# A change to a kernel

A Trainium2 kernel in Tile. Each change is traced through the code before it is run; then its result is given, and at the end why.

## The inputs

From the reference program:

~~~python
kernel_name = 'mk_adj_resnorm_d2_adj_256_fabafa'
def setup_inputs(seed: int = 0):
    np.random.seed(seed)
    _w = jnp.asarray
    def _rec_inputs():
        import jax
        import jax.numpy as jnp
        _gk = jax.random.key(seed)
        x = -0.0002928 + 1 * jax.random.normal(jax.random.fold_in(_gk, 1), (16, 1024, 256), jnp.float32)
        _a = jax.random.bernoulli(jax.random.fold_in(_gk, 2), 0.03125, (1024, 1024))
        _a = jnp.logical_or(_a, jnp.swapaxes(_a, -1, -2))
        _a = jnp.logical_or(_a, jnp.eye(1024, dtype=bool))
        _af = _a.astype(jnp.float32)
        _af = _af * jax.random.uniform(jax.random.fold_in(_gk, 3), (1024, 1024), jnp.float32, 0.05, 5.06092)
        adj = _af
        return x, adj
    x, adj = _rec_inputs()
    def _L0_gnn_setup():
        import jax, jax.numpy as jnp
        import numpy as np
        HEADS = 4
        key = jax.random.key(seed)
        k1, k2, k3 = jax.random.split(key, 3)
        B, N, C = (16, 1024, 256)
        x = jax.random.normal(k1, (B, N, C), dtype=jnp.float32)
        para = jnp.ones((1, C, 32, 32), dtype=jnp.float32)
        adj = jax.random.normal(k2, (N, N), dtype=jnp.float32)
        kv_w = jax.random.normal(k3, (C, 2 * C), dtype=jnp.float32) * 0.02
        return {'x': x, 'para': para, 'adj': adj, 'kv_w': kv_w}
    _L0_gnn_all = _L0_gnn_setup()
    _L0_gnn_in = {k: v for k, v in _L0_gnn_all.items() if k in ('para', 'kv_w', )}
    del _L0_gnn_all
    def _L1_gnn_setup():
        import jax, jax.numpy as jnp
        import numpy as np
        EPS = 1e-05
        def _batchnorm(x, gamma, beta):
            mu = jnp.mean(x, axis=0)
            var = jnp.var(x, axis=0)
            return (x - mu) * jax.lax.rsqrt(var + EPS) * gamma + beta
        key = jax.random.key(seed)
        ks = jax.random.split(key, 4)
        b, n, d, h, o = (32, 2048, 256, 512, 256)
        features = jax.random.normal(ks[0], (b, n, d), dtype=jnp.float32)
        A = jax.random.uniform(ks[1], (n, n), dtype=jnp.float32)
        lim1 = float(np.sqrt(6.0 / (d + h)))
        W1 = jax.random.uniform(ks[2], (h, d), minval=-lim1, maxval=lim1, dtype=jnp.float32)
        b1 = jnp.zeros((h,), jnp.float32)
        lim2 = float(np.sqrt(6.0 / (h + o)))
        W2 = jax.random.uniform(ks[3], (o, h), minval=-lim2, maxval=lim2, dtype=jnp.float32)
        b2 = jnp.zeros((o,), jnp.float32)
        g1 = jnp.ones((h,), jnp.float32)
        be1 = jnp.zeros((h,), jnp.float32)
        g2 = jnp.ones((o,), jnp.float32)
        be2 = jnp.zeros((o,), jnp.float32)
        return {'features': features, 'A': A, 'W1': W1, 'b1': b1, 'g1': g1, 'be1': be1, 'W2': W2, 'b2': b2, 'g2': g2, 'be2': be2}
    _L1_gnn_all = _L1_gnn_setup()
    _L1_gnn_in = {k: v for k, v in _L1_gnn_all.items() if k in ('W1', 'b1', 'g1', 'be1', 'W2', 'b2', 'g2', 'be2', )}
    del _L1_gnn_all
    return {
        "x": x,
        "adj": adj,
        "L0_gnn_para": _L0_gnn_in["para"],
        "L0_gnn_kv_w": _L0_gnn_in["kv_w"],
        "L1_gnn_W1": _L1_gnn_in["W1"],
        "L1_gnn_b1": _L1_gnn_in["b1"],
        "L1_gnn_g1": _L1_gnn_in["g1"],
        "L1_gnn_be1": _L1_gnn_in["be1"],
        "L1_gnn_W2": _L1_gnn_in["W2"],
        "L1_gnn_b2": _L1_gnn_in["b2"],
        "L1_gnn_g2": _L1_gnn_in["g2"],
        "L1_gnn_be2": _L1_gnn_in["be2"],
    }
~~~

## The kernel

This version passes the check below. Parts that the changes do not touch are left out, as marked.

~~~python
from contextlib import ExitStack
import numpy as np
import concourse.bass as bass
import concourse.tile as tile
from concourse import mybir
from concourse.masks import make_identity
from concourse._compat import with_exitstack
F32 = mybir.dt.float32
I32 = mybir.dt.int32
AF = mybir.ActivationFunctionType
ALU = mybir.AluOpType
AX = mybir.AxisListType
# ... lines 13 to 35 left out
):
    nc = tc.nc
    B, N, C = x.shape
    H = 4
    D = C // H
    NCH = N // P
# ... lines 42 to 50 left out
    ps_o = ctx.enter_context(tc.tile_pool(name="g_ps_o", bufs=2, space=PSUM))
# ... lines 52 to 56 left out
        return ps_o.tile([P, D], F32, tag="o", name=name)
# ... lines 58 to 107 left out
    ):
# ... lines 109 to 120 left out
        def prologue(b):
# ... lines 122 to 124 left out
            def step(f, *a):
                steps.append((f, a))
# ... lines 127 to 132 left out
            def transpose_x(c, half):
                pt = tile_t(f"pxT_{b}_{c}_{half}")
# ... lines 135 to 149 left out
            def weights(n):
                w = wgp.tile([P, N], F32, tag="wg", name=f"wg_{b}_{n}")
# ... lines 152 to 157 left out
            def graph_mm(c, part):
                if part == 0:
                    s["pg"] = tile_s(f"pg_{b}_{c}")
# ... lines 161 to 176 left out
            def keys(kc):
                if kc == 0:
                    s["kT"] = qkv.tile([P, CC, N], F32, tag="kT", name=f"kT_{b}")
                ps = tile_s(f"pk_{b}_{kc}")
# ... lines 181 to 188 left out
            def values(pair):
                if pair == 0:
                    s["v"] = qkv.tile([P, NCH, C], F32, tag="v", name=f"v_{b}")
                pt = tile_t(f"pv_{b}_{pair}")
# ... lines 193 to 238 left out
        def transpose_p(i):
            p = A[i]["p"]
            pT = ptp.tile([P, NCH, P], F32, tag="pT", name=f"pT_{i}")
            for half in range(2):
                pt = tile_t(f"ppT_{i}_{half}")
# ... lines 244 to 293 left out
    def transpose_weights(src, dst, rows, colsn, pool):
        t = pool.tile([P, rows // P, colsn], F32, name=f"wl_{rows}")
        nc.sync.dma_start(t, src.rearrange("(r p) c -> p r c", p=P))
        for c in range(colsn // P):
            pt = tile_t(f"pw_{rows}_{c}")
# ... lines 299 to 309 left out
    ):
# ... lines 311 to 337 left out
        for m in range(NCH):
            for half in range(2):
                pt = tile_t(f"pah_{m}_{half}")
# ... lines 341 to 348 left out
        def aggregate(b):
# ... lines 350 to 352 left out
            for c in range(CC):
                ps = tile_s(f"pagg_{b}_{c}")
# ... lines 355 to 363 left out
        def linear1(b):
            t = agg.pop(b)
            ht = hp.tile([P, HC, N], F32, tag="h", name=f"hw_{b}")
            for k in range(HC):
                ps = tile_s(f"ph_{b}_{k}")
# ... lines 369 to 395 left out
    with tc.tile_pool(name="g_o2p", bufs=1) as o2p:
# ... lines 397 to 399 left out
        with tc.tile_pool(name="g_hl", bufs=3) as hl:
            mv1, sg1 = batchnorm_coeffs(bn1_st, cols["g1"], HC, "bn1")
            for b in range(B):
# ... lines 403 to 412 left out
                for c in range(CC):
                    ps = tile_s(f"po2_{b}_{c}")
# ... lines 415 to 429 left out
        with tc.tile_pool(name="g_fin", bufs=4) as fin:
            mv2, sg2 = batchnorm_coeffs(bn2_st, cols["g2"], CC, "bn2")
            for b in range(B):
# ... lines 433 to 440 left out
                for pair in range(NCH // 2):
                    pt = tile_t(f"pf_{b}_{pair}")
# ... lines 443 to 471 left out
):
    nc = tc.nc
    B, N, C = x.shape
    H = 4
    D = C // H
    NCH = N // P
# ... lines 478 to 608 left out
    xp = ctx.enter_context(tc.tile_pool(name="xp", bufs=3))
# ... lines 610 to 622 left out
    ):
# ... lines 624 to 645 left out
        def prologue(b):
# ... lines 647 to 649 left out
            def step(f, *a):
                steps.append((f, a))
# ... lines 652 to 663 left out
            def transpose_x(c, half):
                if c == 0 and half == 0:
                    s["xT"] = xTp.tile([P, CC, N], F32, tag="xT", name=f"xT_{b}")
                pt = tile_t(f"pxT_{b}_{c}_{half}")
# ... lines 668 to 682 left out
            def weights_abs(n):
                w = wgp.tile([P, N], F32, tag="wg", name=f"wg_{b}_{n}")
# ... lines 685 to 694 left out
            def graph_mm(c, n):
                if n == 0:
                    s["pg"] = tile_s(f"pg_{b}_{c}")
# ... lines 698 to 727 left out
            def keys(kc, half):
                if kc == 0 and half == 0:
                    s["kT"] = qkv.tile([P, CC, N], F32, tag="kT", name=f"kT_{b}")
                ps = tile_t(f"pk_{b}_{kc}_{half}")
# ... lines 732 to 738 left out
            def values(pair):
                if pair == 0:
                    s["v"] = qkv.tile([P, NCH, C], F32, tag="v", name=f"v_{b}")
                pt = tile_t(f"pv_{b}_{pair}")
# ... lines 743 to 751 left out
            for i in range(2 * CC):
                first.append((transpose_x, (i // 2, i % 2) if b else (i % 2, i // 2)))
# ... lines 754 to 765 left out
            for n in range(NCH):
                side.append((weights_abs, (n,)))
                side.append((weights_tanh, (n,)))
                if n:
                    side.append((weights_adj, (n - 1,)))
            side.append((weights_adj, (NCH - 1,)))
            return first, steps, side
        PAIRS = H // 2
# ... lines 774 to 795 left out
        def outputs(i):
            b, pr, qh, m = units[i]
            s, p = st[b], A.pop(i)
            if m == 0:
                G[b, pr, qh] = {
                    "po": [tile_o(f"po_{i}_{kh}") for kh in range(2)],
# ... lines 802 to 814 left out
            elif m == 1:
# ... lines 816 to 820 left out
                g["oT"] = op.tile([P, HALF], F32, tag="oT", name=f"oT_{k}")
                nc.scalar.copy(g["oT"], g["po"][0])
                nc.vector.tensor_add(g["oT"], g["po"][1], g["oT"])
        def normalise(b, pr):
            k = b * PAIRS + pr
            last = k == B * PAIRS - 1
            den = tile_s("den_last")[:, H0] if last else tile_t(f"den_{k}")
# ... lines 828 to 837 left out
            for qh in range(2):
                col = small.tile([P, 4, 2], F32, tag="dcol", name=f"dcol_{k}_{qh}")
# ... lines 840 to 871 left out
        def run(fs, k):
            for f, a in fs[:k]:
                f(*a)
            del fs[:k]
# ... lines 876 to 880 left out
        def load_weights():
# ... lines 882 to 897 left out
            for pair in range(HC // 2):
                pt = tile_t(f"pw2_{pair}")
                for j in range(2):
                    k = 2 * pair + j
                    for r in range(CC):
                        nc.tensor.transpose(
                            pt[:, j * C + r * P : j * C + (r + 1) * P],
                            wl["w2"][:, r, k * P : (k + 1) * P], ident,
                        )
                nc.vector.tensor_copy(
                    wl["w2T"][:, 2 * pair : 2 * pair + 2, :].rearrange("p k c -> p (k c)"), pt
                )
        def adjacency_diagonal():
            for n in range(NCH):
                nc.vector.scalar_tensor_tensor(
                    scr, adj_s[:, n, n * P : (n + 1) * P], 1.0, ident,
                    op0=ALU.mult, op1=ALU.mult, accum_out=diag[:, n : n + 1],
                )
        def adjacency_rows(n):
            nc.vector.tensor_reduce(rows[:, n : n + 1], adj_s[:, n, :], AX.X, ALU.add)
        def transpose_adjacency(m, half):
            if half == 0:
                aht[m] = wgp.tile([P, N], F32, tag="wg", name=f"ahT_{m}")
            pt = tile_t(f"pah_{m}_{half}")
            for j in range(4):
                nc.tensor.transpose(
                    pt[:, j * P : (j + 1) * P], adj_s[:, 4 * half + j, m * P : (m + 1) * P], ident
                )
            nc.scalar.activation(
                aht[m][:, half * HALF : (half + 1) * HALF], pt, AF.Identity,
                accum_out=colh[:, half, m : m + 1],
            )
        def degrees():
            nc.vector.tensor_add(deg, colh[:, 0], colh[:, 1])
            nc.vector.tensor_add(deg, deg, rows)
            nc.vector.tensor_sub(deg, deg, diag)
            nc.vector.tensor_scalar(deg, deg, 1.0, None, ALU.add)
            rsqrt(dinv, deg, 0.0)
            nc.sync.dma_start(dinv_d.rearrange("o (n p) -> p (o n)", p=P), dinv)
            aht["row"] = crp.tile([P, N], F32, tag="crow", name="dinv_row")
            nc.sync.dma_start(aht["row"], dinv_d[0].partition_broadcast(P))
        def add_identity():
            for m in range(NCH):
                blk = aht[m][:, m * P : (m + 1) * P]
                nc.gpsimd.tensor_tensor(blk, blk, ident, ALU.add)
        def scale_adjacency(m):
            nc.vector.scalar_tensor_tensor(
                aht[m], aht[m], dinv[:, m : m + 1], aht["row"], op0=ALU.mult, op1=ALU.mult
            )
        def adjacency_sums(i):
            if i == 0:
                aht["T"] = adjp.tile([P, 4, NCH // 2, HALF], F32, tag="adj", name="aT")
            lo, hi = aht[i], aht[i + NCH // 2]
            right_sums(
                nc.vector, [aht["T"][:, q, i, :] for q in range(4)],
                lo[:, H0], lo[:, H1], hi[:, H0], hi[:, H1],
            )
        x1l = {}
        def load_x1l(b):
            x1l[b] = xp.tile([P, NCH, C], F32, tag="x", name=f"x1l_{b}")
            nc.sync.dma_start(x1l[b], x1_d[b])
        agg = {}
        def aggregate_first(m):
            if m == 0:
                agg[0] = xTp.tile([P, CC, N], F32, tag="xT", name="agg_0")
                agg["ps"] = [[tile(f"pagg_{i}") for i in range(2)] for tile in (tile_o, tile_t)]
            for c in (1, 0):
                for half, hs in enumerate((H0, H1)):
                    nc.tensor.matmul(
                        agg["ps"][c][half], x1l[0][:, m, c * P : (c + 1) * P], aht[m][:, hs],
                        start=(m == 0), stop=(m == NCH - 1),
                    )
            if m == NCH - 1:
                for c in (1, 0):
                    for half, hs in enumerate((H0, H1)):
                        nc.scalar.copy(agg[0][:, c, hs], agg["ps"][c][half])
        BURST = 2
        bursts = [range(i, i + BURST) for i in range(0, len(units), BURST)]
        PERB = PER // BURST
        with tc.manual_schedule(engines={mybir.EngineType.PE, mybir.EngineType.Activation, mybir.EngineType.DVE}):
# ... lines 978 to 994 stand in the diff
                    outputs(i)
                b, pr, qh, m = units[bursts[j][-1]]
                if m == NCH - 1 and qh == 1:
                    sums.append((normalise, (b, pr)))
                    for q in range(2):
                        full.append((residual, (b, pr, q)))
# ... lines 1001 to 1020 stand in the diff
                12: [(adjacency_rows, (6,))],
                13: [(adjacency_rows, (7,))],
                15: [(adjacency_diagonal, ())],
            }
            for j in range(len(bursts)):
                b, u = j // PERB, j % PERB
                for i in bursts[j]:
                    scores(i)
                if u == 0:
                    steps, side = next_steps, next_side
                    next_first, next_steps, next_side = [], [], []
                if j:
                    back(j - 1)
                if u == 5 and b + 2 < B:
                    load_x(b + 2)
                    next_first, next_steps, next_side = prologue(b + 2)
# ... lines 1037 to 1050 stand in the diff
                            run(steps, 1)
                            run(side, 2)
                        if i == 1:
                            run(sums, 1)
                        if i in (2, 3, 5):
                            run(full, 1)
                    run(side, 99)
                    run(full, 1)
                elif u == 4:
                    run(late, 1)
                    keys_last = steps[:1] if b else []
                    del steps[: len(keys_last)]
                    for n in range(NCH):
                        run(steps, 1)
                        if n == 3:
                            run(late, 1)
                    run(keys_last, 1)
                elif u == 8:
                    run(next_first, 3)
                    for n in range(NCH):
                        run(steps, 1)
                        if n == 3:
                            run(next_first, 2)
                    run(sums, 1)
                elif u > 8:
                    run(next_side, 2 - u % 2)
                if b == B - 2:
                    run(before_last.get(u, []), 9)
                if b == B - 1:
                    run(last.get(u, []), 9)
            j = len(bursts)
# ... lines 1082 to 1088 stand in the diff
                elif m == 4:
                    adjacency_sums(3)
                aggregate_first(m)
                if m == 1:
                    run(sums, 1)
                if m == 4:
                    run(full, 2)
            late.clear()
            x_last = st.pop(B - 1)["x"]
            last_statistics, last_apply = layernorm_steps(x_last, f"l0_{B - 1}")
            last_statistics()
    attention_psum.close()
    w1T, w2T = wl["w1T"], wl["w2T"]
    def batchnorm(stats, gamma, beta, k, name):
        mv = const.tile([P, k, 2], F32, name=f"{name}_mv")
        sg = const.tile([P, k], F32, name=f"{name}_sg")
        sh = const.tile([P, k], F32, name=f"{name}_sh")
        def coefficients(j):
            g, s = sg[:, j : j + 1], sh[:, j : j + 1]
            nc.vector.bn_aggr(mv[:, j, :], stats[:, j].rearrange("p a s -> p (a s)"))
            rsqrt(g, mv[:, j, 1:2], EPS)
            nc.gpsimd.tensor_tensor(g, g, gamma[:, j : j + 1], ALU.mult)
            nc.gpsimd.tensor_tensor(s, mv[:, j, 0:1], g, ALU.mult)
            nc.gpsimd.tensor_tensor(s, beta[:, j : j + 1], s, ALU.subtract)
        return coefficients, sg, sh
    manual = ExitStack()
    manual.enter_context(
        tc.manual_schedule(
            engines={mybir.EngineType.PE, mybir.EngineType.Activation, mybir.EngineType.DVE}
        )
    )
    with (
        tc.tile_pool(name="ps8", bufs=8, space=PSUM) as ps8,
        tc.tile_pool(name="strt", bufs=1) as strt,
        tc.tile_pool(name="strs", bufs=2) as strs,
        tc.tile_pool(name="aggp", bufs=1) as aggp,
        tc.tile_pool(name="hp", bufs=2) as hp,
    ):
        def bank(name):
            return ps8.tile([P, HALF], F32, tag="bank", name=name)
        def temps(k):
            return lambda key, name: strt.tile([P, HALF], F32, tag=f"{key}{k}", name=f"{key}_{name}")
        bn1_st = strt.tile([P, HC, 2 * B, 6], F32, name="bn1_st")
        wS = strt.tile([P, 4, C], F32, name="wS")
        F0, F1 = slice(0, C), slice(C, FH)
        left_sums(
            nc.gpsimd, [wS[:, i, :] for i in range(4)],
            w1T[:, 0, F0], w1T[:, 1, F0], w1T[:, 0, F1], w1T[:, 1, F1],
        )
        x1S = {}
        def x1_sums(b):
            x1S[b] = strs.tile([P, 4, NCH // 2, P], F32, tag="x1S", name=f"x1S_{b}")
            xt = x1l[b]
            left_sums(
                nc.gpsimd, [x1S[b][:, i] for i in range(4)],
                xt[:, M0, C0], xt[:, M1, C0], xt[:, M0, C1], xt[:, M1, C1],
            )
        def aggregate(b):
            pool, tag = (aggp, "agg") if b % 2 else (xTp, "xT")
            t = agg[b] = pool.tile([P, CC, N], F32, tag=tag, name=f"agg_{b}")
            xt, S, aT = x1l[b], x1S[b], aht["T"]
            def mm(k, ps, start):
                for i in range(NCH // 2):
                    lo, hi = aht[i], aht[i + NCH // 2]
                    left, right = {
                        1: (xt[:, i, C0], lo[:, H0]),
                        2: (xt[:, i + NCH // 2, C0], hi[:, H0]),
                        3: (S[:, 3, i, :], hi[:, H1]),
                        4: (xt[:, i + NCH // 2, C1], aT[:, 3, i, :]),
                        5: (S[:, 0, i, :], aT[:, 0, i, :]),
                        6: (S[:, 1, i, :], aT[:, 1, i, :]),
                        7: (S[:, 2, i, :], aT[:, 2, i, :]),
                    }[k]
                    nc.tensor.matmul(
                        ps, left, right, start=(start and i == 0), stop=(i == NCH // 2 - 1),
                        skip_group_check=True,
                    )
            out = (t[:, 0, H0], t[:, 0, H1], t[:, 1, H0], t[:, 1, H1])
            return products(f"agg{b}", bank, out, mm, temps("a"), None)
        def linear1(b):
            t = agg.pop(b)
            ht = hp.tile([P, HC, N], F32, tag="h", name=f"hw_{b}")
            tT = strs.tile([P, 4, HALF], F32, tag="tT", name=f"tT_{b}")
            right_sums(
                nc.vector, [tT[:, i, :] for i in range(4)],
                t[:, 0, H0], t[:, 0, H1], t[:, 1, H0], t[:, 1, H1],
            )
            steps = []
            for g in range(2):
                up, low = g, 2 + g
                def mm(k, ps, start, g=g):
                    f0 = slice(g * P, (g + 1) * P)
                    f1 = slice(C + g * P, C + (g + 1) * P)
                    left, right = {
                        1: (w1T[:, 0, f0], t[:, 0, H0]),
                        2: (w1T[:, 1, f0], t[:, 1, H0]),
                        3: (wS[:, 3, f0], t[:, 1, H1]),
                        4: (w1T[:, 1, f1], tT[:, 3, :]),
                        5: (wS[:, 0, f0], tT[:, 0, :]),
                        6: (wS[:, 1, f0], tT[:, 1, :]),
                        7: (wS[:, 2, f0], tT[:, 2, :]),
                    }[k]
                    nc.tensor.matmul(ps, left, right, start=start, stop=True, skip_group_check=True)
                places = ((up, H0, 0), (up, H1, 1), (low, H0, 0), (low, H1, 1))
                out = [ht[:, k, hs] for k, hs, _ in places]
                bias = (cols["b1"][:, up : up + 1], cols["b1"][:, low : low + 1])
                steps += products(f"h{b}_{g}", bank, out, mm, temps("h"), bias)
                def stats(places=places, out=out):
                    for (k, _, half), o in zip(places, out):
                        nc.vector.bn_stats(bn1_st[:, k, 2 * b + half, :], o)
                steps.append(stats)
            steps.append(lambda: nc.gpsimd.dma_start(h_d[b], ht))
            return steps
        top = const.tile([P, 2], F32, name="top")
        def denominators_range():
            nc.vector.tensor_reduce(top[:, 0:1], r_all, AX.XYZ, ALU.max)
            nc.vector.tensor_reduce(top[:, 1:2], r_all, AX.XYZ, ALU.min)
            nc.vector.tensor_scalar(top[:, 0:1], top[:, 0:1], DEN_LIMIT, None, ALU.is_le)
            nc.vector.tensor_scalar(top[:, 1:2], top[:, 1:2], 1.0 / DEN_LIMIT, None, ALU.is_ge)
        def denominators_good():
            pgood = bank("pgood")
            nc.tensor.matmul(pgood[0:1, 0:2], ones[:, 0:1], top, start=True, stop=True)
            good = const.tile([1, 1], F32, name="good")
            nc.vector.tensor_reduce(good, pgood[0:1, 0:2], AX.X, ALU.add)
            goodi = const.tile([1, 1], I32, name="goodi")
            nc.vector.tensor_copy(goodi, good)
            nc.gpsimd.dma_start(good_d, goodi)
        def run_linear(steps, k):
            while steps and k:
                name = steps[0].__name__
                steps.pop(0)()
                k -= name.startswith("p")
            while steps and not steps[0].__name__.startswith("p"):
                steps.pop(0)()
        x1_sums(1)
        lin = linear1(0)
        for b in range(1, B):
            if 1 < b < B - 1:
                load_x1l(b + 1)
                x1_sums(b + 1)
            elif b == B - 1:
                h0 = []
                for i in range(2):
                    t = xp.tile([P, 2, N], F32, tag="x", name=f"hl_0_{i}")
                    nc.sync.dma_start(t, h_d[0][:, 2 * i : 2 * i + 2, :])
                    h0 += [t[:, 0, :], t[:, 1, :]]
            steps = aggregate(b)
            for i, step in enumerate(steps):
# ... lines 1237 to 1244 stand in the diff
                    load_x1l(2)
                    x1_sums(2)
            lin = later
            if b == 1:
                denominators_range()
            if b == 2:
                denominators_good()
        coefficients1, sg1, sh1 = batchnorm(bn1_st, cols["g1"], cols["be1"], HC, "bn1")
        def scale_shift1(h, k):
            nc.scalar.activation(
                h, h, AF.Relu, bias=sh1[:, k : k + 1], scale=sg1[:, k : k + 1]
            )
        t = agg.pop(B - 1)
        ht = hp.tile([P, HC, N], F32, tag="h", name=f"hw_{B - 1}")
        for k in range(HC):
            ps = [bank(f"ph_{k}_{half}") for half in range(2)]
            for half, hs in enumerate((H0, H1)):
                for c in range(CC):
                    nc.tensor.matmul(
                        ps[half], w1T[:, c, k * P : (k + 1) * P], t[:, c, hs],
                        start=(c == 0), stop=(c == CC - 1),
                    )
            for half, hs in enumerate((H0, H1)):
                nc.scalar.activation(
                    ht[:, k, hs], ps[half], AF.Identity, bias=cols["b1"][:, k : k + 1]
                )
                nc.vector.bn_stats(bn1_st[:, k, 2 * (B - 1) + half, :], ht[:, k, hs])
            coefficients1(k)
            if k > 1:
                scale_shift1(h0[k - 2], k - 2)
        for k in range(2, HC):
            scale_shift1(h0[k], k)
        nc.gpsimd.dma_start(h_d[B - 1], ht)
    graph.close()
    part_psum = open_psum()
    with tc.tile_pool(name="hl", bufs=2) as hl, tc.tile_pool(name="o2p", bufs=1) as o2p:
        o2T = [
            o2p.tile([P, CC, N], F32, tag=f"o2_{b}", name=f"o2_{b}") for b in range(B)
        ]
        bn2_st = o2p.tile([P, CC, 2 * B, 6], F32, name="bn2_st")
        xf = {}
        def load_x1(b, pool, tag):
            xf[b] = pool.tile([P, NCH, C], F32, tag=tag, name=f"xf_{b}")
            nc.sync.dma_start(xf[b], x1_d[b])
        coefficients2, sg2, sh2 = batchnorm(bn2_st, cols["g2"], cols["be2"], CC, "bn2")
        hs_of = {0: h0}
        def load_h(b):
            ht = hl.tile([P, HC, N], F32, tag="hl", name=f"hl_{b}")
            nc.sync.dma_start(ht, h_d[b])
            hs_of[b] = [ht[:, k, :] for k in range(HC)]
        load_h(1)
        for b in range(B):
            if b + 2 < B:
                load_h(b + 2)
            if b + 1 < B:
                for k in range(HC):
                    scale_shift1(hs_of[b + 1][k], k)
            h = hs_of.pop(b)
            pss = [tile_s(f"po2_{b}_{c}") for c in range(CC)]
            def mm(c, k, hs):
                nc.tensor.matmul(
                    pss[c][:, hs], w2T[:, k, c * P : (c + 1) * P], h[k][:, hs],
                    start=(k == 0), stop=(k == HC - 1),
                )
            if b == 0:
                for ks in (range(HC // 2), range(HC // 2, HC)):
                    for c in range(CC):
                        for k in ks:
                            for hs in (H0, H1):
                                mm(c, k, hs)
            for c in range(CC):
                ps = pss[c]
                last = b == B - 1 and c == CC - 1
                if b:
                    for k, hs in (
                        [(k, hs) for hs in (H0, H1) for k in range(HC)] if last
                        else [(k, hs) for k in range(HC) for hs in (H0, H1)]
                    ):
                        mm(c, k, hs)
                if last:
# ... lines 1325 to 1343 left out
        ):
            pairs = {}
            def load_x1_pair(b):
                pairs[b] = hl.tile([P, 2, NCH, C], F32, tag="hl", name=f"xf_{b}_{b + 1}")
# ... lines 1348 to 1362 left out
                    held[b] = ps_held.tile([P, N], F32, tag="held", name=f"held_{b}")
# ... lines 1364 to 1368 left out
            def residual2(b, between):
                xt = xf[b]
                st = small.tile([P, NCH, 6], F32, tag="ln_st", name=f"st_l1_{b}")
                for pair in range(2):
                    pt = ps_sum.tile([P, HALF], F32, tag="sum", name=f"pf_{b}_{pair}")
# ... lines 1374 to 1415 left out
            def finish(b, rstd, nmr):
                xt, hx = xf.pop(b), held.pop(b)
                y = o2T[b].rearrange("p c n -> p (c n)").rearrange("p (n c) -> p n c", c=C)
                last = b == B - 1
                for n in (0, 1, 2, 3) if last else (0, 1):
# ... lines 1421 to 1424 left out
                for n in (4, 5, 6, 7) if last else (4, 5, 6, 7, 2, 3):
# ... lines 1426 to 1430 left out
                if last:
# ... lines 1432 to 1437 left out
                elif b + 7 < B and not 3 <= b < 7:
# ... lines 1439 to 1465 left out
def kernel(**inputs):
# ... lines 1467 to 1473 left out
    for name in _INS:
        a = _np.ascontiguousarray(inputs[name])
        arrays[f"in_{name}_dram"] = a
        args.append(nc.dram_tensor(f"in_{name}_dram", a.shape, _mybir.dt.from_np(a.dtype), kind="ExternalInput").ap())
    for i, (shape, dtype) in enumerate(_OUTS):
        dt = _mybir.dt.from_np(_np.dtype(dtype))
        args.append(nc.dram_tensor(f"out_{i}_dram", shape, dt, kind="ExternalOutput").ap())
# ... lines 1481 to 1484 left out
~~~

## The check

Each version is built for the chip and then run in the instruction-level simulator with its race detector on. The run must end, and the outputs must be finite and agree with the reference within bounds. A version can fail by a data race, a semaphore race, a deadlock, NaN or inf, wrong values, a read of memory that it has not written, or a refusal by the build. The simulator fills memory that was never written with NaN and refuses most reads of bytes that still belong to an earlier tile. Tile gives a tile its slot at its first write; tiles of one tag take their slots in the order in which the code first writes them, while other ready work may be reordered; a deadlock over slots is found when the kernel is built.

## Change 1, to the kernel above

~~~diff
--- before.py
+++ after.py
@@ -978,17 +978,20 @@
             first, steps, side = prologue(0)
             run(first, 6)
             next_first, next_steps, next_side = prologue(1)
-            for _ in range(8):
+            for i in range(8):
                 run(steps, 1)
                 run(side, 2)
-            run(next_first, 5)
+                if i == 4:
+                    run(next_first, 1)
+            run(next_first, 4)
             for n in range(NCH):
                 run(side, 2)
                 run(steps, 1)
                 if n:
                     run(next_side, 3)
-            run(next_side, 99)
-            run(next_steps, 8)
+            for _ in range(8):
+                run(next_steps, 1)
+                run(next_side, 1)
             full, sums, late = [], [], []
             def back(j):
                 for i in bursts[j]:
@@ -1001,20 +1004,14 @@
                     if pr == PAIRS - 1:
                         late.append((statistics_x1, (b,)))
                         late.append((finish_x1, (b,)))
-            last = {
-                0: [(transpose_adjacency, (m, h)) for m in (0, 1) for h in (0, 1)],
-                4: [(transpose_adjacency, (m, h)) for m in (2, 3) for h in (0, 1)],
-                6: [(transpose_adjacency, (m, h)) for m in (4, 5) for h in (0, 1)],
-                8: [(transpose_adjacency, (m, h)) for m in (6, 7) for h in (0, 1)],
-                5: [(load_x1l, (0,))],
-                7: [(load_x1l, (1,))],
-                9: [(degrees, ())],
-                10: [(transpose_weights, ())],
-                12: [(add_identity, ())],
-                15: [(scale_adjacency, (0,))],
-            }
+            last = {u: [(transpose_adjacency, (u, h)) for h in (0, 1)] for u in range(NCH)}
+            for u, todo in (
+                (1, (load_weights,)), (6, (load_x1l, 0)), (9, (degrees,)), (11, (transpose_weights,)),
+                (12, (add_identity,)), (13, (load_x1l, 1)), (14, (scale_adjacency, 0)),
+                (14, (scale_adjacency, 1)), (15, (scale_adjacency, 2)), (15, (scale_adjacency, 3)),
+            ):
+                last.setdefault(u, []).append((todo[0], todo[1:]))
             before_last = {
-                6: [(load_weights, ())],
                 8: [(adjacency_rows, (n,)) for n in (0, 1, 2, 3)],
                 10: [(adjacency_rows, (4,))],
                 11: [(adjacency_rows, (5,))],
@@ -1037,14 +1034,14 @@
                 if b == B - 1:
                     if u == 0:
                         run(sums, 1)
-                    elif u in (2, 4, 12):
+                    elif u in (2, 9, 13):
                         run(full, 2)
-                    elif u == 5:
-                        run(late, 1)
-                    elif u == 7:
-                        run(late, 1)
                     elif u == 8:
                         run(sums, 1)
+                    elif u == 11:
+                        run(late, 1)
+                    elif u == 12:
+                        run(late, 1)
                 elif u == 0:
                     for i in range(7):
                         if b:
@@ -1082,7 +1079,7 @@
             back(j - 1)
             for m in range(NCH):
                 if m == 0:
-                    for k in range(1, NCH):
+                    for k in range(4, NCH):
                         scale_adjacency(k)
                 elif m < 4:
                     adjacency_sums(m - 1)
@@ -1237,8 +1234,8 @@
                 step()
                 if i == len(steps) - 1 and b < B - 1:
                     later = linear1(b)
-                if b > 1 or i > 0:
-                    run_linear(lin, 3 if b == 1 and i in (3, 5) else 2)
+                if i:
+                    run_linear(lin, 3 if i in (1, 6) else 2)
                 if b == 1 and i == 0:
                     last_apply()
                     nc.gpsimd.dma_start(x1_d[B - 1], x_last)
~~~

### Trace

1. Hunks in order.
 - Head: one `next_first` entry moves to i == 4, four follow later. The last `next_side` entries interleave with eight `next_steps`. PSUM tags behind `tile_t`/`tile_s`, SBUF tags "xT", "wg", "kT", "v".
 - `last`: transposes go to one m per u for u = 0..7 (tag "wg"). `load_weights` moves from b = 14, u = 6 to b = 15, u = 1. `load_x1l` moves to 6 and 13 (tag "x"), `transpose_weights` to 11, scalings 0..3 to 14 and 15.
 - Drain of b = 15: `full` at 2, 9, 13 (was 2, 4, 12); `late` at 11 and 12 (was 5 and 7).
 - Tail: `range(4, NCH)` replaces `range(1, NCH)` for scaling.
 - Linear: `run_linear` counts and start index; PSUM tag "bank", 8 slots.

2. Head, side list. `side` holds 2 + 7·3 + 1 = 24 entries. `if n: run(next_side, 3)` runs 21 of them and leaves tanh 7, adj 6, adj 7. The new loop runs up to eight singly, so all three run after steps 0, 1 and 2. Do the first eight `next_steps` need adj 6 or adj 7? In the steady state, u = 9..15 run 1+2+1+2+1+2+1 = 10 side entries, and at u = 0 step i runs with 10 + 2i behind it. A graph step n needs entry 5 + 3n; at n = 6 that is 23 against 22. The eighth step is named `keys_last`. These counts suggest keys and values, which need no weights. Even a graph order 0..7 would find adj 6 before step 6 and adj 7 before step 7.

3. Head, first list. The count is 1 + 4 = 5, as before. Can the early entry block? It runs after step 4 of b = 0, while steps 5..7 are still to come. If it were `transpose_x(0, 0)` of b = 1 it would first-write "xT" while `xT_0` still had readers, and with one slot in `xTp` the DVE order would lock. Four entries of `first` are the `2 * CC` transposes, and five are run per batch after b = 0, so a fifth likely exists; its place in the list and the `bufs` of `xTp` are in left-out lines. The 1 + 4 split fits a non-transpose entry at the front. If that entry claims a row for the weights, the old code also issued it with 8 side entries of b = 0 still to come. No printed line shows a fault, so this remains an unproved risk.

4. `last` construction. The comprehension binds u into each argument tuple, so no closure is late. `(load_weights,)` gives `(load_weights, ())` and `(load_x1l, 0)` gives `(load_x1l, (0,))`. The later loop over u leaves a stale u, but `b, u = j // PERB, j % PERB` rewrites it. Each list has at most three entries and `run(..., 9)` takes all. Keys 9, 11, 12, 13, 14, 15 come from `setdefault`.

5. Adjacency chain. Transposes m = 0..7 with both halves finish at u = 7. `degrees` at 9 reads `colh`, `rows` (b = 14, through u = 13) and `diag` (b = 14, u = 15). `add_identity` at 12 follows. Scaling of 0, 1 is at u = 14 and of 2, 3 at u = 15; then `range(4, NCH)` scales 4..7 at m = 0. Each tile is scaled exactly once, after the identity and before `aggregate_first(0)` or `adjacency_sums(0)` at m = 1. `aht["T"]`, in tag "adj", is written only in that tail, after every printed reader of `adj_s`. The GpSimd-to-VectorE edge on `aht[m]` is a tracked tile dependency.

6. "wg" slots. Steps of b = 15 are drained at b = 14, u = 0, 4, 8 (7 + 9 + 8 = 24), so its weights have no reader left when `ahT_0` is first written at b = 15, u = 0. The old schedule wrote `ahT_0` and `ahT_1` at that same u. The new one only delays later tiles.

7. "x" slots, `bufs=3`. Entering b = 15, x_13 was finished by `late` during b = 14; x_14 and x_15 are live. `x1l_0` at u = 6 can take x_13's slot. `x1l_1` at u = 13 needs x_14, whose residuals run at 2 and 9, statistics at 11 and `finish_x1` at 12. The drain precedes `run(last.get(u...))`, and 13 is after 12, so the load never stands before the last reader. `x1l_2` still follows `last_apply()`.

8. Order in `full`. At b = 15, u = 0 it holds residuals (14,0,0), (14,0,1), (14,1,0), (14,1,1). u = 2 takes the first two. `back` at u = 8 appends (15,0,0), (15,0,1). u = 9 takes (14,1,*), and u = 13 takes (15,0,*). Statistics for 14 at u = 11 therefore see all four residuals. The tail's `run(full, 2)` at m = 4 gets (15,1,*).

9. Does the delay to u = 9 hold too many "oT" or "dcol" tiles? Assume residuals read them. At u = 8 the live ones are two for (14,1) and two for (15,0): four. In any earlier batch, u = 0 creates the (b-1,1) pair while the (b-1,0) pair waits for `full` at i = 2, 3: also four. The next "oT" comes at u = 12, after (14,1) has left at 9. The peak is unchanged.

10. `load_weights` later. `transpose_weights` at 11 is still after the load at 1, and `left_sums` on `w1T` comes after the loop. The tag of its buffers is left out. The load now falls after kT and v of older batches have been released, so a shared tag of those sees fewer live tiles.

11. Linear. `linear1` makes two groups. The seven-product `mm` maps give 14 p-steps if each product is one step. With seven aggregate steps, i = 1..6 run 3+2+2+2+2+3 = 14. The old b = 1 run gave 2+2+3+2+3+2 = 14, and b > 1 gave 7·2 = 14. Nothing is lost at `lin = later`, and the trailing non-p store runs through the second `while`.

12. Banks. Before aggregate steps 2..6 the linear phase, mod 7, is now 3, 5, 0, 2, 4. Old phases were 2, 4, 0, 2, 5 and 4, 6, 1, 3, 5. The new values equal or lie between old ones for steps 2 to 5. At step 6 the new 4 stands beside old 5. `products` is left out, so the exact peak is not shown; the aggregate's step count stays the same. At i = 6 `linear1(b)` issues `right_sums` into a second "tT" buffer (`bufs=2`), and "h" also has two.

13. Weighing. Data order, slot lifetimes and list totals close on printed lines. The riskiest access is the early `next_first` entry against "xT", followed by the new bank interleaving; either would appear as a slot deadlock, but no printed line forces one. The closest closing line for the moved loads is `elif u == 12: run(late, 1)` before `load_x1l` at 13. The forecast is a pass.

Verdict before the run: it passes the check (chance of passing: 80 in 100).

### Result

The version passed the check. It also gave the right result on a Trainium2 chip.

## Why change 1 passed

A near version deadlocked:

~~~text
DeadlockException: Deadlock detected!
Tile x1l_1_10768 (needed by I-10769, InstDMACopy from kernel.py::958) is waiting for a slot of tag 'x' of pool 'xp' (bufs=3); all of that tag's slots are held by x1l_0_10430, x_14_8527, x_15_9183.
Tile oT_60_10338 (needed by I-10339, InstTensorCopy from kernel.py::822) is waiting for a slot of tag 'oT' of pool 'op' (bufs=4); all of that tag's slots are held by oT_56_9753, oT_57_9911, oT_58_10054, oT_59_10165.
Tile po_488_0_10368 (needed by I-10371, InstMatmult from kernel.py::809) is waiting for a slot of tag 'o' of pool 'ps_o' (bufs=2); all of that tag's slots are held by po_480_0_10212, po_480_1_10213.
[cut]
~~~

From that version to this one:

~~~diff
--- before.py
+++ after.py
@@ -1035,5 +1035,5 @@
                     if u == 0:
                         run(sums, 1)
-                    elif u in (9, 10, 13):
+                    elif u in (2, 9, 13):
                         run(full, 2)
                     elif u == 8:
~~~

The tightest place is tag "oT" of pool 'op', four slots by the message. Batch 15 starts with oT_56 to oT_59 held: 56 and 57 belong to (14, 0), 58 and 59 to (14, 1).

A pair half has eight units and a burst has two. So `back` at u = 4 completes the first half of (15, 0), and u = 8 the second. Those are likely where oT_60 and oT_61 are first written, as the group-end condition is left out.

`elif u in (2, 9, 13): run(full, 2)` issues residuals (14, 0, 0) and (14, 0, 1) at u = 2, so two slots can return before u = 4. The pair at u = 9 clears (14, 1) before the write near u = 12.

The near version had `(9, 10, 13)`. No batch-14 residual was issued before the oT_60 copy, and the message shows exactly oT_56 to oT_59 holding the tag. po_488_0 then waits on po_480, which that copy reads. x_14 cannot be finished, so `(13, (load_x1l, 1))` waits as well.

The rule comes from the code and the message: under `manual_schedule` on PE, Activation and DVE, a tile first written on one of those engines must not wait for a slot whose release waits for that write or for work issued behind it on that engine. Tile found that deadlock while building.

The trace in hindsight. Step 9 reached the decisive tag and its peak of four, but on an assumption that residuals read "oT" and without the slot count. The message gives four and makes that reader likely.

False in step 9: "u = 0 creates the (b-1,1) pair". At u = 0 only the second half ends; the first ends at u = 12 of the batch before. The total of four still stands.

False in step 6: "The new one only delays later tiles". Only `ahT_1` moves later, from u = 0 to 1. `ahT_2` to `ahT_7` move earlier, to u = 2..7 from 4, 4, 6, 6, 8, 8. The step's other ground, that the steps of b = 15 are drained during b = 14, does not depend on this.

Step 13 ranked "xT" and the banks as riskiest and closed on `elif u == 12`. The near run broke on "oT", which the u = 2 entry protects.

Steps 3, 6, 10, 11 and 12 leaned on left-out lines. The pass settles that none of these causes a build deadlock here.

To carry over. When queued readers are moved later under a manual schedule, count for each tag they release the tiles written before the new place, and check that a release is issued before the write that needs one slot more than the pool has.
